# Prologue task order and PSUM bank assignment, tail of the feed-forward stage, and split of the final store

A Trainium2 kernel in raw Bass, reviewed for correctness before it was run.

## The reference

~~~python
import numpy as np
import jax
import jax.numpy as jnp
def _softmax(x, axis=-1):
    return jax.nn.softmax(x, axis=axis)
def _gelu(x):
    return jax.nn.gelu(x, approximate=True)
def _silu(x):
    return jax.nn.silu(x)
def _sigmoid(x):
    return jax.nn.sigmoid(x)
def _layernorm(x, axis=-1, eps=1e-05):
    m = jnp.mean(x, axis=axis, keepdims=True)
    v = jnp.var(x, axis=axis, keepdims=True)
    return (x - m) / jnp.sqrt(v + eps)
def _scatter_add(tgt, idx, src, axis=0):
    return tgt.at[idx].add(src)
def _segment_sum(src, seg, n):
    return jax.ops.segment_sum(src, seg, n)
kernel_name = 'mk_flamingo_gated_d1_seqx_r8_4ef6cb'
def setup_inputs(seed: int=0):
    np.random.seed(seed)
    _w = jnp.asarray
    def _rec_inputs():
        import jax
        import jax.numpy as jnp
        _rk = jax.random.key(seed)
        x = -0.0002928 + 1 * jax.random.normal(jax.random.fold_in(_rk, 1), (32, 128, 128), jnp.float32)
        _lenS = 128 - jax.random.randint(jax.random.fold_in(_rk, 7), (32,), 0, max(1, 128 // 4) + 1, jnp.int32)
        _lenS2 = 120 - jax.random.randint(jax.random.fold_in(_rk, 8), (32,), 0, max(1, 120 // 4) + 1, jnp.int32)
        _ctx_1024P = jax.random.normal(jax.random.fold_in(_rk, 11), (32, 16, 128), jnp.float32)
        _ctx_1024c = jax.random.dirichlet(jax.random.fold_in(_rk, 511), 0.3 * jnp.ones((16,), jnp.float32), (32, 120))
        _ctx_1024t = jnp.einsum('bsk,bkd->bsd', _ctx_1024c, _ctx_1024P)
        _ctx_1024t = _ctx_1024t * jax.lax.rsqrt(jnp.mean(jnp.square(_ctx_1024t)) + 1e-12) * 0.953939
        ctx_1024 = -1.39393e-06 + 0.999914 * (_ctx_1024t + 0.3 * jax.random.normal(jax.random.fold_in(_rk, 611), (32, 120, 128), jnp.float32))
        _validS = jnp.arange(128)[None, :] < _lenS[:, None]
        _validS2 = jnp.arange(120)[None, :] < _lenS2[:, None]
        _causal = jnp.tril(jnp.ones((128, 128), dtype=bool))
        mask_Bx1x1xS2_ik0 = jnp.where(jnp.broadcast_to(_validS2[:, None, None, :], (32, 1, 1, 120)), 0, 1).astype(jnp.int32)
        _g = jax.random.normal(jax.random.fold_in(_rk, 9001), (2, 1), jnp.float32)
        _g = jnp.sign(_g) * jnp.maximum(jnp.abs(_g), 1.0) + (_g == 0) * 1.0
        g_xattn = _g[0]
        g_ffn = _g[1]
        return (x, ctx_1024, mask_Bx1x1xS2_ik0, g_xattn, g_ffn)
    x, ctx_1024, mask_Bx1x1xS2_ik0, g_xattn, g_ffn = _rec_inputs()
    def _L0_xattn_setup():
        import jax, jax.numpy as jnp
        import numpy as np
        EMBED_DIM = 128
        NUM_HEADS = 16
        HEAD_DIM = EMBED_DIM // NUM_HEADS
        key = jax.random.key(seed)
        ks = jax.random.split(key, 10)
        B, Sq, Skv, D = (2, 256, 256, EMBED_DIM)
        query = jax.random.normal(ks[0], (B, Sq, D), dtype=jnp.float32)
        k_in = jax.random.normal(ks[1], (B, Skv, D), dtype=jnp.float32)
        v_in = jax.random.normal(ks[2], (B, Skv, D), dtype=jnp.float32)
        mask = jax.random.randint(ks[3], (B, 1, 1, Skv), 0, 2, dtype=jnp.int32)
        mask = mask.at[..., 0].set(1)
        s = 1.0 / np.sqrt(D)
        Wq = jax.random.normal(ks[4], (D, D), dtype=jnp.float32) * s
        Wk = jax.random.normal(ks[5], (D, D), dtype=jnp.float32) * s
        Wv = jax.random.normal(ks[6], (D, D), dtype=jnp.float32) * s
        bq = jax.random.normal(ks[7], (D,), dtype=jnp.float32) * 0.01
        bk = jax.random.normal(ks[8], (D,), dtype=jnp.float32) * 0.01
        bv = jax.random.normal(ks[9], (D,), dtype=jnp.float32) * 0.01
        return {'query': query, 'key': k_in, 'value': v_in, 'mask': mask, 'Wq': Wq, 'bq': bq, 'Wk': Wk, 'bk': bk, 'Wv': Wv, 'bv': bv}
    _L0_xattn_all = _L0_xattn_setup()
    _L0_xattn_in = {k: v for k, v in _L0_xattn_all.items() if k in ('Wq', 'bq', 'Wk', 'bk', 'Wv', 'bv')}
    del _L0_xattn_all
    def _L0_ffn_setup():
        import jax, jax.numpy as jnp
        import numpy as np
        EPS = 1e-08
        def _ternary_linear(x, w):
            alpha = jnp.mean(jnp.abs(w))
            w_t = jnp.sign(w) * (jnp.abs(w) > 0.5 * alpha).astype(w.dtype)
            w_q = w + jax.lax.stop_gradient(w_t - w)
            d = x.shape[-1]
            rms = jnp.sqrt(jnp.sum(x * x, axis=-1, keepdims=True)) / jnp.sqrt(jnp.asarray(d, x.dtype))
            x_norm = x / (rms + EPS)
            return jnp.einsum('bsd,fd->bsf', x_norm, w_q)
        key = jax.random.key(seed)
        k1, k2, k3 = jax.random.split(key, 3)
        d_model, d_ff = (128, 512)
        B, S = (4, 512)
        x = jax.random.normal(k1, (B, S, d_model), dtype=jnp.float32)
        w_up = jax.random.normal(k2, (d_ff, d_model), dtype=jnp.float32) * 0.02
        w_down = jax.random.normal(k3, (d_model, d_ff), dtype=jnp.float32) * 0.02
        return {'x': x, 'w_up': w_up, 'w_down': w_down}
    _L0_ffn_all = _L0_ffn_setup()
    _L0_ffn_in = {k: v for k, v in _L0_ffn_all.items() if k in ('w_up', 'w_down')}
    del _L0_ffn_all
    return {'x': x, 'ctx_1024': ctx_1024, 'mask_Bx1x1xS2_ik0': mask_Bx1x1xS2_ik0, 'g_xattn': g_xattn, 'g_ffn': g_ffn, 'L0_xattn_Wq': _L0_xattn_in['Wq'], 'L0_xattn_bq': _L0_xattn_in['bq'], 'L0_xattn_Wk': _L0_xattn_in['Wk'], 'L0_xattn_bk': _L0_xattn_in['bk'], 'L0_xattn_Wv': _L0_xattn_in['Wv'], 'L0_xattn_bv': _L0_xattn_in['bv'], 'L0_ffn_w_up': _L0_ffn_in['w_up'], 'L0_ffn_w_down': _L0_ffn_in['w_down']}
def reference(x, ctx_1024, mask_Bx1x1xS2_ik0, g_xattn, g_ffn, L0_xattn_Wq, L0_xattn_bq, L0_xattn_Wk, L0_xattn_bk, L0_xattn_Wv, L0_xattn_bv, L0_ffn_w_up, L0_ffn_w_down):
    import jax
    import jax.numpy as jnp
    def _L0_xattn_ref(query, key, value, mask, Wq, bq, Wk, bk, Wv, bv):
        import jax, jax.numpy as jnp
        import numpy as np
        EMBED_DIM = 128
        NUM_HEADS = 16
        HEAD_DIM = EMBED_DIM // NUM_HEADS
        B, Sq, D = query.shape
        Skv = key.shape[1]
        H, hd = (NUM_HEADS, HEAD_DIM)
        Q = (query @ Wq.T + bq).reshape(B, Sq, H, hd).transpose(0, 2, 1, 3)
        K = (key @ Wk.T + bk).reshape(B, Skv, H, hd).transpose(0, 2, 1, 3)
        V = (value @ Wv.T + bv).reshape(B, Skv, H, hd).transpose(0, 2, 1, 3)
        scale = jnp.sqrt(jnp.asarray(hd, dtype=jnp.float32))
        scores = jnp.einsum('bhqd,bhkd->bhqk', Q, K) / scale
        scores = jnp.where(mask == 0, -jnp.inf, scores)
        attn = jax.nn.softmax(scores, axis=-1)
        out = jnp.einsum('bhqk,bhkd->bhqd', attn, V)
        out = out.transpose(0, 2, 1, 3).reshape(B, Sq, H * hd)
        return out
    def _L0_ffn_ref(x, w_up, w_down):
        import jax, jax.numpy as jnp
        import numpy as np
        EPS = 1e-08
        def _ternary_linear(x, w):
            alpha = jnp.mean(jnp.abs(w))
            w_t = jnp.sign(w) * (jnp.abs(w) > 0.5 * alpha).astype(w.dtype)
            w_q = w + jax.lax.stop_gradient(w_t - w)
            d = x.shape[-1]
            rms = jnp.sqrt(jnp.sum(x * x, axis=-1, keepdims=True)) / jnp.sqrt(jnp.asarray(d, x.dtype))
            x_norm = x / (rms + EPS)
            return jnp.einsum('bsd,fd->bsf', x_norm, w_q)
        h = jax.nn.gelu(_ternary_linear(x, w_up), approximate=False)
        return _ternary_linear(h, w_down)
    x = x + jnp.tanh(g_xattn[0]) * _L0_xattn_ref(_layernorm(x, axis=-1), ctx_1024, ctx_1024, mask_Bx1x1xS2_ik0, L0_xattn_Wq, L0_xattn_bq, L0_xattn_Wk, L0_xattn_bk, L0_xattn_Wv, L0_xattn_bv)
    x = x + jnp.tanh(g_ffn[0]) * _L0_ffn_ref(_layernorm(x, axis=-1), L0_ffn_w_up, L0_ffn_w_down)
    return x
_drawn_inputs = setup_inputs
def setup_inputs(seed=0):
    import zlib
    import numpy as np
    out = dict(_drawn_inputs(seed))
    spreads = {}
    factors = {'L0_xattn_bq': 25.237, 'L0_xattn_bk': 64.0, 'L0_xattn_bv': 7.142}
    for name, (base, spread) in spreads.items():
        noise = np.random.default_rng([zlib.crc32(name.encode()), seed]).standard_normal(out[name].shape)
        drawn = base * np.exp(spread * noise) if base else spread * noise
        out[name] = jnp.asarray(drawn.astype(out[name].dtype))
    for name, factor in factors.items():
        out[name] = (out[name] * factor).astype(out[name].dtype)
    return out
~~~

## The kernel before

This version passed the check below.

Parts that the change does not touch are left out, as marked.

~~~python
from contextlib import ExitStack
import concourse.bass as bass
from concourse import mybir
F32 = mybir.dt.float32
F32R = mybir.dt.float32r
BF16 = mybir.dt.bfloat16
I32 = mybir.dt.int32
ALU = mybir.AluOpType
ACT = mybir.ActivationFunctionType
AX = mybir.AxisListType
B, S, D = 32, 128, 128
KV = 120
H, HD = 16, 8
F = 512
NB = 4
QUADS = B // NB
G, J = 4, 4
C = 4
FC = F // 128
FS = 3
LN_EPS = 1e-5
RMS_EPS = 1e-8
SCALE = float(HD) ** -0.5
VC = 32
def flamingo_kernel(nc, x, context, mask, g_xattn, g_ffn, wq, bq, wk, bk, wv, bv, w_up, w_down, out):
    ctx = ExitStack()
    with ctx:
        def sb(name, shape, dt=F32):
            return ctx.enter_context(nc.sbuf_tensor(name, shape, dt))
        def psum(name, shape):
            return ctx.enter_context(nc.psum_tensor(name, shape, F32))
        def sem(name):
            return ctx.enter_context(nc.semaphore(name))
# ... lines 34 to 215 left out
        rinv_ok = sem("rinv_ok")
        res_ok = sem("res_ok")
        st_out = sem("st_out")
        EXP0, O0, X20 = 2, 1, 1
        GELU0, SUM0, MEANSQ0, FT0, RES0 = FC, 1, 1, 1, 1
        up_banks = ps_s + ps_st
        XT, CT, QP, KP, VP = "x", "context", "Q", "K", "V"
        QR = ["Q's rows 0", "Q's rows 1", "Q's rows 2", "Q's rows 3"]
        KR = ["K's rows 0", "K's rows 1", "K's rows 2", "K's rows 3"]
        tasks_at = {(0, 0): (XT,), (0, 1): (CT, QP), (0, 2): (KP,), (0, 3): (QR[0],),
                    (1, 0): (KR[0],), (1, 1): (KR[1],), (1, 2): (KR[2],), (1, 3): (KR[3],),
                    (2, 0): (QR[1],), (2, 1): (QR[2],), (2, 2): (QR[3],), (3, 3): (VP,)}
        bank_of = {XT: ps_p[1], CT: ps_p[0], QP: ps_p[1], KP: ps_p[0], QR[0]: ps_p[1], KR[0]: ps_p[0],
                   KR[1]: ps_p[1], KR[2]: ps_p[0], KR[3]: ps_p[1], QR[1]: ps_p[0], QR[2]: ps_p[1],
                   QR[3]: ps_p[0], VP: ps_p[0]}
        first_tasks = (XT, CT, QP, KP, VP, *KR, *QR)
        first_bank_of = dict(zip(first_tasks, (ps_p[0], ps_p[1], ps_st[0], ps_st[1], ps_o, ps_p[0], ps_p[1],
                                               ps_s[0], ps_s[1], ps_st[0], ps_st[1], ps_t, ps_o)))
        SEGMENTS = (slice(0, B + 1 - 2 * NB), slice(B + 1 - 2 * NB, B + 1 - NB), slice(B + 1 - NB, B + 1))
        block = ctx.enter_context(nc.Block())
        def quads(eng, step):
            with eng.Fori(0, QUADS // 2 - 1) as it:
                for par in range(2):
                    step(it, par, 2)
            step(QUADS // 2 - 1, 0, 1)
            step(QUADS // 2 - 1, 1, 0)
        def quads_deep(eng, step):
            with eng.Fori(0, QUADS // 2 - 2) as it:
                for par in range(2):
                    step(it, par, 3)
            for last in range(4):
                step(QUADS // 2 - 2 + last // 2, last % 2, 3 - last)
        @block.sync
        def _(sp):
            def load_x(q, par):
                sp.dma_start(xs[:, bass.ds(q * NB + 1, NB), :], x[bass.ds(q * NB, NB)].rearrange("b s d -> s b d")) \
                    .then_inc(ld_x[par], 16)
            sp.dma_start(mask_rows[:], mask).then_inc(ld_masks, 16)
# ... lines 254 to 277 left out
            def spread(rows, width, slots, done, half):
                n = NB // 2 * width
                for j in range(J):
                    sp.dma_start(slots[half][32 * j:32 * j + 32, :, j].rearrange("p g b s -> p g (b s)").bitcast(F32),
                                 rows[32 * j:32 * j + 32, :, half * n:(half + 1) * n].bitcast(F32)) \
                        .then_inc(done[half], 16)
            def spread_quad(q, par, first=False):
                if first:
                    sp.wait_ge(pad_ok, 1)
                k_flat = k_rows[par][:].rearrange("p g b k -> p g (b k)")
                sp.wait_ge(krows_ok, G * (q + 1))
                spread(k_flat, KV, k_slots, kslots_ok, 0)
                if first:
                    sp.wait_ge(pad_ok, 2)
                sp.wait_ge(qrows_ok, G * (q + 1))
                spread(q_rows[par], S, q_slots, qslots_ok, 0)
                if first:
                    sp.wait_ge(pad_ok, 3)
                else:
                    sp.wait_ge(s_ps, G * NB * q)
                spread(k_flat, KV, k_slots, kslots_ok, 1)
                if first:
                    sp.wait_ge(pad_ok, 4)
                else:
                    sp.wait_ge(st_ps, G * NB * q)
                spread(q_rows[par], S, q_slots, qslots_ok, 1)
            spread_quad(0, 0, first=True)
            def step(k, par, ahead):
                q = 2 * k + par
                if ahead == 2:
                    sp.wait_ge(invalid_ok, q + 2)
                    load_mask(q + 2)
                    sp.wait_ge(ct_ps, q + 1)
                    load_context(q + 2, par)
                    load_x(q + 2, par)
                if ahead:
                    spread_quad(q + 1, 1 - par)
            quads(sp, step)
            with sp.Fori(0, QUADS) as q:
                sp.wait_ge(res_ok, RES0 + NB * (q + 1))
                sp.dma_start(out[bass.ds(q * NB, NB)].rearrange("b s d -> s b d"),
                             xs[:, bass.ds(q * NB + 1, NB), :]).then_inc(st_out, 16)
            sp.wait_ge(st_out, 16 * QUADS)
        @block.gpsimd
        def _(pool):
            pool.memset(ident[:], 0.0).then_inc(ident_zero, 1)
            pool.wait_ge(ident_zero, 1)
            pool.affine_select(out=ident[:], in_=ident[:], compare_op=ALU.not_equal, fill=1.0, base=0,
                               pattern=[[-1, 128]], channel_multiplier=1).then_inc(ident_ok, 1)
            pool.memset(ones[:], 1.0).then_inc(ones_ok, 1)
            pool.memset(minus_half[:], -0.5).then_inc(power_ok, 1)
            pool.memset(half[:], 0.5).then_inc(power_ok, 1)
# ... lines 330 to 339 left out
            def add_bias(q):
                pool.wait_ge(xn_ok, NB * (q + 1))
                pool.tensor_tensor(xs[:, bass.ds(q * NB + 1, NB), :], xs[:, bass.ds(q * NB + 1, NB), :],
                                   gated_bias[:].rearrange("p (o n) -> p o n", o=1).to_broadcast([S, NB, D]),
                                   ALU.add).then_inc(xb_ok, 1)
            pool.wait_ge(valid_ok, 1)
            diagonals(0)
            pool.wait_ge(power_ok, 3)
            deviations(0)
            pool.memset(k_slots[0][:].bitcast(F32), 0.0).then_inc(pad_ok, 1)
            diagonals(1)
            pool.memset(q_slots[0][:].bitcast(F32), 0.0).then_inc(pad_ok, 1)
            pool.memset(k_slots[1][:].bitcast(F32), 0.0).then_inc(pad_ok, 1)
            deviations(1)
            pool.memset(q_slots[1][:].bitcast(F32), 0.0).then_inc(pad_ok, 1)
            pool.wait_ge(gbias_ok, 1)
            add_bias(0)
            pool.memset(v_blocks[1], 0.0).then_inc(vzero_ok, 1)
            add_bias(1)
            def roots(n):
                cols = SEGMENTS[n]
# ... lines 361 to 374 left out
            def low_parts(q, par):
                for c in range(FS):
                    pool.wait_ge(hhi_ok, FS * q + c + 1)
                    pool.tensor_tensor(h_lo[par][:, c, :], act_h[par][:, c, :], h_hi[par][:, c, :].bitcast(F32),
                                       ALU.subtract).then_inc(hlo_ok, 1)
            low_parts(0, 0)
            roots(2)
            low_parts(1, 1)
            def stage(k, par, ahead):
                q = 2 * k + par
                pool.wait_ge(meansq_ok, MEANSQ0 + q + 1)
# ... lines 386 to 392 left out
        def _(act):
# ... lines 394 to 402 left out
            for n in range(3):
                act.wait_ge(wt_ps, n + 1)
                if n < 2:
                    act.activation(w_t[:, n, :], ps_s[n % 2][:, 0:D], ACT.Copy).then_inc(wt_ok, 1)
                else:
                    act.wait_ge(tanh_ok, 1)
                    act.activation(w_t[:, n, :], ps_s[n % 2][:, 0:D], ACT.Copy, scale=tanh_g[:, 0:1]) \
                        .then_inc(wt_ok, 1)
            def evacuate(task, q, par, bank):
                if task == XT:
                    act.wait_ge(xt_ps, q + 1)
                    act.activation(xn_t[:], bank[:], ACT.Copy).then_inc(xt_ok, 1)
                elif task == CT:
                    act.wait_ge(ct_ps, q + 1)
                    act.activation(context_t[:].rearrange("p b k -> p (b k)"), bank[:, 0:NB * KV], ACT.Copy) \
                        .then_inc(ct_ok, 1)
                elif task == QP:
                    act.wait_ge(q_ps, q + 1)
                    act.activation(q_hi[:], bank[:], ACT.Identity, bias=q_bias[:, 0:1]).then_inc(qhi_ok, 1)
                elif task == KP:
                    act.wait_ge(k_ps, q + 1)
                    act.activation(k_hi[:], bank[:, 0:NB * KV], ACT.Identity, bias=k_bias[:, 0:1]) \
                        .then_inc(khi_ok, 1)
                elif task in KR:
                    g = KR.index(task)
                    act.wait_ge(krows_ps, G * q + g + 1)
                    act.activation(k_rows[par][:, g].rearrange("p b k -> p (b k)"), bank[:, 0:NB * KV], ACT.Copy) \
                        .then_inc(krows_ok, 1)
                elif task in QR:
                    g = QR.index(task)
                    act.wait_ge(qrows_ps, G * q + g + 1)
                    act.activation(q_rows[par][:, g, :], bank[:], ACT.Copy).then_inc(qrows_ok, 1)
            act.wait_ge(ld_bias, 48)
            for task in (XT, CT, QP, KP, KR[0], KR[2], QR[0], QR[2]):
                evacuate(task, 0, 0, first_bank_of[task])
            act.activation(att_t[:], ident[:, 0:1].to_broadcast([128, 2 * S]).rearrange("p (a b) -> p a b", a=2),
                           ACT.Identity, bias=1.0, scale=0.0).then_inc(o_ok, O0)
            def high_part(q):
                act.wait_ge(yt_ps, q + 1)
                act.activation(y_hi[:], ps_p[0][:], ACT.Copy).then_inc(yhi_ok, 1)
            def step(k, par, ahead):
                q = 2 * k + par
                for b in range(NB):
                    t = NB * q + b
                    if ahead == 0 and b == 3:
                        for n, dst in enumerate((wu_t[:], wd_t[:].rearrange("p c d -> p (c d)"))):
                            act.wait_ge(ternt_ps, n + 1)
                            act.activation(dst, ps_p[n][:], ACT.Copy).then_inc(ternt_ok, 1)
                    for g in range(G):
                        act.wait_ge(st_ps, G * t + g + 1)
                        act.activation(probs[:, g].rearrange("p j s -> p (j s)"), ps_st[g % 2][0:KV, :], ACT.Exp,
                                       scale=SCALE).then_inc(exp_ok, 1)
                        if ahead:
# ... lines 456 to 476 left out
            square(0, 0)
            def stage(k, par, ahead):
                q = 2 * k + par
                if ahead:
# ... lines 481 to 485 left out
                act.wait_ge(down_ps, q + 1)
                act.activation(ffn_t[:], ps_o[:], ACT.Copy, scale=tanh_g[:, 1:2]).then_inc(ft_ok, 1)
            quads(act, stage)
        @block.tensor
        def _(pe):
            def warm_up(n):
                for _ in range(n):
                    pe.matmul(ps_p[1][:, 0:128], ident[:], ident[:], start=True, stop=True)
            pe.wait_ge(ident_ok, 1)
            warm_up(3)
            pe.wait_ge(maskf_ok, 1)
            pe.transpose(ps_o[0:KV, 0:B], mask_rows_f[:], ident[0:B, 0:B]).then_inc(maskt_ps, 1)
            pe.wait_ge(valid_ok, 1)
            pe.wait_ge(ones_ok, 1)
            pe.matmul(ps_t[0:KV, 0:B], ones[0:KV, 0:KV], valid[:], start=True, stop=True).then_inc(count_ps, 1)
            warm_up(6)
            pe.wait_ge(ld_w, 48)
            for n in range(3):
                if n == 2:
                    pe.wait_ge(wt_ok, 1)
                pe.transpose(ps_s[n % 2][:, 0:D], w_raw[:, n, :], ident[:]).then_inc(wt_ps, 1)
            warm_up(3)
            def prepare(task, k, par, first=False):
                q = 2 * k + par
                bank = (first_bank_of if first else bank_of)[task]
                if task == XT:
                    pe.wait_ge(xn_ok, NB * (q + 1))
                    for b in range(NB):
                        mm = pe.transpose(bank[:, b * S:(b + 1) * S], xn[:, b, :], ident[:])
                    mm.then_inc(xt_ps, 1)
                elif task == CT:
                    if not first:
                        pe.wait_ge(v_ok, (G + 2) * q)
                    pe.wait_ge(fill_ok, NB * (q + 1) + 1)
                    pe.wait_ge(ld_ctx[par], 16 * (k + 1))
                    for b in range(NB):
                        mm = pe.matmul(bank[:, b * KV:(b + 1) * KV], context_in[:, par, b, :], fill[:, b, :],
                                       start=True, stop=True)
                    mm.then_inc(ct_ps, 1)
                elif task == QP:
                    if first:
                        pe.wait_ge(wt_ok, 3)
                    pe.wait_ge(xt_ok, q + 1)
                    pe.matmul(bank[:], w_t[:, 0, :], xn_t[:], start=True, stop=True).then_inc(q_ps, 1)
                elif task == KP:
                    pe.wait_ge(ct_ok, q + 1)
                    pe.matmul(bank[:, 0:NB * KV], w_t[:, 1, :], context_t[:].rearrange("p b k -> p (b k)"),
                              start=True, stop=True).then_inc(k_ps, 1)
                elif task == VP:
                    pe.wait_ge(ct_ok, q + 1)
                    if not first:
                        pe.wait_ge(qrows_ok, G * (q + 1))
                    for b in range(NB):
                        mm = pe.matmul(bank[0:KV, b * D:(b + 1) * D], context_t[:, b, :], w_t[:, 2, :],
                                       start=True, stop=True)
                    mm.then_inc(v_ps, 1)
                elif task in KR:
                    g = KR.index(task)
                    if g == 0:
                        pe.wait_ge(sel_ok, 1)
                        pe.wait_ge(khi_ok, q + 1)
                        pe.wait_ge(klo_ok, q + 1)
                    elif not first:
                        if g == 1:
                            pe.wait_ge(qrows_ok, G * q + 1)
                        else:
                            pe.wait_ge(krows_ok, G * q + g - 1)
                    pe.matmul(bank[:, 0:NB * KV], select["k_hi_sel"][:, g, :], k_hi[:], start=True, stop=False)
                    pe.matmul(bank[:, 0:NB * KV], select["k_lo_sel"][:, g, :], k_lo[:], start=False, stop=True) \
                        .then_inc(krows_ps, 1)
                else:
                    g = QR.index(task)
                    if g == 0:
                        pe.wait_ge(sel_ok, 1)
                        pe.wait_ge(qhi_ok, q + 1)
                        pe.wait_ge(qlo_ok, q + 1)
                    if first:
                        if g == 3:
                            pe.wait_ge(v_ok, G + 2)
                    elif g == 3:
                        pe.wait_ge(qrows_ok, G * q + 2)
                    elif g:
                        pe.wait_ge(krows_ok, G * q + g + 2)
                    pe.matmul(bank[:], select["q_hi_sel"][:, g, :], q_hi[:], start=True, stop=False)
                    pe.matmul(bank[:], select["q_lo_sel"][:, g, :], q_lo[:], start=False, stop=True) \
                        .then_inc(qrows_ps, 1)
            def scores(t, b, par, g, first=False):
                if g >= 2 or not first:
                    pe.wait_ge(max_ok, G * t + g - 1)
                pe.matmul(ps_s[g % 2][:, 0:J * KV], q_rows[par][:, g, b * S:(b + 1) * S],
                          k_slots[b // 2][:, g, :, b % 2, :], start=True, stop=True).then_inc(s_ps, 1)
            def shifted(t, b, par, g):
                pe.wait_ge(exp_ok, EXP0 + G * t + g - 1)
                pe.wait_ge(max_ok, G * t + g + 1)
                bank = ps_st[g % 2][0:KV, :]
                pe.matmul(bank, k_rows[par][:, g, b, :], q_slots[b // 2][:, g, :, b % 2, :], start=True, stop=False)
                for j in range(J):
                    mm = pe.matmul(bank[:, j * S:(j + 1) * S],
                                   neg_max[:, b % 2, J * g + j:J * g + j + 1].to_broadcast([S, KV]),
                                   ident_b[:], start=False, stop=(j == J - 1))
                mm.then_inc(st_ps, 1)
            def products(t, q, b, par, g):
                pe.wait_ge(exp_ok, EXP0 + G * t + g + 1)
                if g == 0:
                    pe.wait_ge(o_ok, O0 + t)
                    if b == 0:
                        pe.wait_ge(v_ok, (G + 2) * (q + 1))
                half_of = slice(0, S) if g < 3 else slice(S, 2 * S)
                for j in range(J):
                    mm = pe.matmul(ps_o[32 * j:32 * j + 32, half_of], v_blocks[par][:, b, J * g + j, :],
                                   probs[:, g, j, :], start=(g in (0, 3)), stop=(g in (2, 3)))
                if g == 3:
                    mm.then_inc(o_ps, 1)
            def turn_back(t):
                pe.wait_ge(o_ok, O0 + t)
                pe.wait_ge(x2_ok, X20 + t)
                for n in range(2):
                    mm = pe.transpose(ps_t[:, n * S:(n + 1) * S], att_t[:, n, :], ident[:])
                mm.then_inc(t_ps, 1)
            for task in first_tasks:
                prepare(task, 0, 0, first=True)
            pe.wait_ge(krows_ok, G)
            warm_up(14)
            pe.wait_ge(qrows_ok, G)
            pe.wait_ge(kslots_ok[0], 16 * J)
            for g in range(G):
                scores(0, 0, 0, g, first=True)
                warm_up(1)
            pe.wait_ge(ident_b_ok, 1)
            pe.wait_ge(share_ok, 1)
            def turn_y(q):
                pe.wait_ge(y_ok, NB * (q + 1))
                for b in range(NB):
                    mm = pe.transpose(ps_p[0][:, b * S:(b + 1) * S], y[:, b, :], ident[:])
                mm.then_inc(yt_ps, 1)
            def step(k, par, ahead):
                q = 2 * k + par
                for b in range(NB):
                    t = NB * q + b
                    if ahead == 0 and b == 0:
                        pe.wait_ge(abs_ok, 2)
                        pe.matmul(ps_p[1][:, 0:2], ones[:], abs_sum[:], start=True, stop=True).then_inc(abs_ps, 1)
                    if b % 2 == 0:
                        pe.wait_ge(qslots_ok[b // 2], 16 * J * (q + 1))
                    for g in range(G):
# ... lines 631 to 648 left out
                        if ahead == 0 and (b, g) == (2, 3):
                            pe.wait_ge(tern_ok, 2)
                            for n in range(2):
                                for c in range(FC):
                                    mm = pe.transpose(ps_p[n][:, c * 128:(c + 1) * 128],
                                                      tern[:, n, c * 128:(c + 1) * 128], ident[:])
                                mm.then_inc(ternt_ps, 1)
                        if ahead == 0 and (b, g) == (3, 1):
                            pe.wait_ge(ternt_ok, 2)
                            turn_y(0)
# ... lines 659 to 661 left out
            def up(q):
                pe.wait_ge(yhi_ok, q + 1)
                pe.wait_ge(ylo_ok, q + 1)
                for c in range(FC):
                    w = wu_t[:, c * 128:(c + 1) * 128]
                    pe.wait_ge(gelu_ok, FC * q + c + 1)
                    pe.matmul(up_banks[c][:], w, y_hi[:], start=True, stop=False)
                    pe.matmul(up_banks[c][:], w, y_lo[:], start=False, stop=True).then_inc(up_ps, 1)
            def sum_squares(b, par):
                return pe.matmul(ps_p[1][:, b:b + 1], square_sum[:, par, b * S:(b + 1) * S],
                                 ones[:, 0:1], start=True, stop=True)
            def down(q, par):
                pe.wait_ge(ft_ok, FT0 + q)
                for c in range(FS, FC):
                    pe.wait_ge(gelu_ok, GELU0 + FC * q + c + 1)
                    pe.matmul(ps_o[:], wd_t[:, c, :].bitcast(F32), act_h[par][:, c, :], start=(c == FS), stop=False)
                pe.wait_ge(sqsum_ok, SUM0 + q + 1)
                pe.wait_ge(meansq_ok, MEANSQ0 + q)
                for c in range(FS):
                    pe.wait_ge(hhi_ok, FS * q + c + 1)
                    pe.matmul(ps_o[:], wd_t[:, c, :], h_hi[par][:, c, :], start=False, stop=False)
                    pe.wait_ge(hlo_ok, FS * q + c + 1)
                    mm = pe.matmul(ps_o[:], wd_t[:, c, :], h_lo[par][:, c, :], start=False, stop=(c == FS - 1))
                    if c < FS - 1:
                        sum_squares(c, par)
                mm.then_inc(down_ps, 1)
                for b in range(FS - 1, NB):
                    mm = sum_squares(b, par)
                mm.then_inc(ssq_ps, 1)
            def turn_out(q):
                pe.wait_ge(ft_ok, FT0 + q + 1)
                pe.wait_ge(res_ok, RES0 + NB * q)
                for b in range(NB):
                    mm = pe.transpose(ps_t[:, b * D:(b + 1) * D], ffn_t[:, b * S:(b + 1) * S], ident[:])
                mm.then_inc(back_ps, 1)
            up(0)
            turn_back(B)
            turn_y(1)
            def stage(k, par, ahead):
                q = 2 * k + par
                if ahead:
                    up(q + 1)
                if ahead == 2:
                    turn_y(q + 2)
                down(q, par)
                turn_out(q)
            quads(pe, stage)
        @block.vector
        def _(dve):
            dve.wait_ge(ld_masks, 16)
            dve.tensor_copy(mask_rows_f[:], mask_rows[:]).then_inc(maskf_ok, 1)
            def ahead_of(k, par, piece, q_before=True):
                q = 2 * k + par
                if piece == 0:
                    dve.wait_ge(ld_mask, 16 * (q + 1))
                    dve.tensor_scalar(invalid[:].rearrange("p b k -> p (b k)"), mask_in[:], 0.0, None, ALU.is_equal) \
                        .then_inc(invalid_ok, 1)
                elif piece == 1:
                    dve.wait_ge(ld_x[par], 16 * (k + 1))
                    for b in range(NB):
                        dve.bn_stats(stats[:, b, :], xs[:, q * NB + b + 1, :]).then_inc(stats_ok, 1)
                elif piece in (2, 3):
                    if q_before:
                        dve.wait_ge(xt_ps, q)
                        dve.wait_ge(ct_ps, q)
                    dve.wait_ge(invalid_ok, q + 1)
                    dve.wait_ge(stats_ok, NB * (q + 1))
                    for b in range(2 * piece - 4, 2 * piece - 2):
                        dve.wait_ge(diag_ok, NB * q + b + 1)
# ... lines 731 to 743 left out
            piece_at = {(1, 1): 0, (1, 2): 1, (1, 3): 2, (2, 0): 4, (2, 1): 3, (2, 2): 5, (2, 3): 6}
            def evacuate(task, q, par, bank):
                if task == QP:
                    dve.wait_ge(qhi_ok, q + 1)
# ... lines 748 to 755 left out
                elif task == VP:
# ... lines 757 to 759 left out
                    for g in range(G):
                        dve.tensor_tensor(v_store[par][0:KV, :, J * g:J * g + J, (g % 3) * HD:(g % 3 + 1) * HD],
                                          bank[0:KV].rearrange("p (b g j i) -> p b g j i", b=NB, g=G, j=J)[:, :, g],
                                          keep.rearrange("p (b o n) -> p b o n", o=1, n=1).to_broadcast([KV, NB, J, HD]),
                                          ALU.mult).then_inc(v_ok, 1)
                    dve.tensor_copy(bass.AP(v_store[par], 24, [[NB * H * VC, KV], [H * VC, NB], [J * VC + 1, 3], [VC, J]]),
                                    keep.rearrange("p (b o n) -> p b o n", o=1, n=1).to_broadcast([KV, NB, 3, J])) \
                        .then_inc(v_ok, 1)
                    dve.tensor_copy(v_blocks[par][:, :, 12:16, 24],
                                    keep.rearrange("p (b o) -> p b o", o=1).to_broadcast([KV, NB, J])) \
                        .then_inc(v_ok, 1)
            def maximum(t, b, g):
                dve.wait_ge(s_ps, G * t + g + 1)
# ... lines 773 to 775 left out
            def finish(t):
# ... lines 777 to 780 left out
                dve.reciprocal(inv_den[:, 0:12].rearrange("p (a j) -> p a j", a=3),
                               first[:, :, 24:27].rearrange("p j a -> p a j")).then_inc(den_ok, 1)
                dve.reciprocal(inv_den[:, 12:16], second[:, :, 24]).then_inc(den_ok, 1)
                dve.wait_ge(den_ok, 2 * t + 1)
# ... lines 785 to 792 left out
                dve.wait_ge(att_ok, 2 * t + 2)
                dve.tensor_tensor(xs[:, t, :], xs[:, t, :], att[:], ALU.add).then_inc(x2_ok, 1)
            def measure(t):
                dve.bn_stats(stats2[:, t], xs[:, t, :]).then_inc(stats2_ok, 1)
            dve.wait_ge(maskt_ps, 1)
            dve.tensor_scalar(valid[:], ps_o[0:KV, 0:B], 0.0, None, ALU.not_equal).then_inc(valid_ok, 1)
            dve.memset(var2[:], 0.0).then_inc(fill_ok, 1)
            ahead_of(0, 0, 1)
            dve.wait_ge(count_ps, 1)
            dve.tensor_scalar(valid_n[:], ps_t[0:KV, 0:B], 1.0, None, ALU.max).then_inc(count_ok, 1)
            dve.wait_ge(stats_ok, NB)
            ahead_of(0, 0, 4)
            dve.wait_ge(count_ok, 1)
            dve.reciprocal(valid_share[:], valid_n[:]).then_inc(count_ok, 1)
            dve.wait_ge(count_ok, 2)
            dve.wait_ge(valid_ok, 1)
            dve.tensor_tensor(valid_share[:], valid_share[:], valid[:], ALU.mult).then_inc(share_ok, 1)
            ahead_of(0, 0, 0)
            ahead_of(0, 0, 5)
            ahead_of(0, 0, 6)
            dve.wait_ge(share_ok, 1)
            ahead_of(0, 0, 2, q_before=False)
            ahead_of(0, 0, 3, q_before=False)
            dve.wait_ge(sel_zero, 4)
            dve.wait_ge(ident_ok, 1)
            parts = {"q_hi_sel": (0, 1), "q_lo_sel": (2, 3), "k_hi_sel": (0, 2), "k_lo_sel": (1, 3)}
            for n, cs in parts.items():
                for c in cs:
                    last = dve.tensor_copy(
                        select[n][:].rearrange("p g (j c i) -> p g j c i", j=J, c=C)[:, :, :, c, :],
                        ident[:].rearrange("p (g j i) -> p g j i", g=G, j=J))
            last.then_inc(sel_ok, 1)
            evacuate(QP, 0, 0, first_bank_of[QP])
            evacuate(KP, 0, 0, first_bank_of[KP])
            evacuate(VP, 0, 0, first_bank_of[VP])
            for g in (1, 3):
                dve.wait_ge(krows_ps, g + 1)
                dve.tensor_copy(k_rows[0][:, g].rearrange("p b k -> p (b k)"), first_bank_of[KR[g]][:, 0:NB * KV]) \
                    .then_inc(krows_ok, 1)
            for g in (1, 3):
                dve.wait_ge(qrows_ps, g + 1)
                dve.tensor_copy(q_rows[0][:, g, :], first_bank_of[QR[g]][:]).then_inc(qrows_ok, 1)
            dve.wait_ge(tanh_ok, 1)
            dve.wait_ge(ld_bias, 48)
            dve.tensor_scalar(gated_bias[:], v_bias[:], tanh_g[:, 0:1], None, ALU.mult).then_inc(gbias_ok, 1)
            dve.tensor_copy(ident_b[:], ident[:]).then_inc(ident_b_ok, 1)
            for piece in range(5):
                ahead_of(0, 1, piece)
            dve.memset(inv_den[:], 0.0).then_inc(exp_ok, EXP0)
            dve.memset(mean_gap[:], 0.0).then_inc(gelu_ok, GELU0)
            dve.memset(xs[:, 0, :], 0.0).then_inc(x2_ok, X20)
            for g in range(2):
                maximum(0, 0, g)
            ahead_of(0, 1, 5)
            ahead_of(0, 1, 6)
            for g in range(2, G):
                maximum(0, 0, g)
            dve.wait_ge(x2_ok, X20)
            raws = [wu_raw[:].rearrange("p c d -> p (c d)"), wd_raw[:]]
            def weight_sums():
                dve.wait_ge(ld_ffn, 32)
                for n in range(2):
                    dve.tensor_reduce(abs_sum[:, n:n + 1], raws[n], AX.X, ALU.add, apply_absolute_value=True) \
                        .then_inc(abs_ok, 1)
            def weights_below():
                dve.wait_ge(abs_ps, 1)
                dve.tensor_scalar(thresh[:], ps_p[1][:, 0:2], 1.0 / (F * D), 0.5, ALU.mult, ALU.mult).then_inc(thresh_ok, 1)
                dve.tensor_scalar(neg_thresh[:], ps_p[1][:, 0:2], 1.0 / (F * D), -0.5, ALU.mult, ALU.mult) \
                    .then_inc(thresh_ok, 1)
                dve.wait_ge(thresh_ok, 2)
# ... lines 863 to 897 left out
            def low_part(q):
                dve.wait_ge(yhi_ok, q + 1)
                dve.tensor_tensor(y_lo[:], ps_p[0][:], y_hi[:].bitcast(F32), ALU.subtract).then_inc(ylo_ok, 1)
            def step(k, par, ahead):
                q = 2 * k + par
# ... lines 903 to 945 left out
            dve.memset(thresh[:], 0.0).then_inc(sqsum_ok, SUM0)
            dve.memset(rms_inv[:], 0.0).then_inc(res_ok, RES0)
            dve.memset(mean_sq[:], 0.0).then_inc(meansq_ok, MEANSQ0)
            dve.memset(neg_thresh[:], 0.0).then_inc(ft_ok, FT0)
# ... lines 950 to 966 left out
            moments_of(2)
            dve.wait_ge(yt_ps, 2)
            norm(2)
            add_squares(0, 0)
            scales_of(2)
            high_parts(1, 1)
            low_part(2)
            add_squares(1, 1)
            dve.wait_ge(scale2_ok, 3)
            def stage(k, par, ahead):
                q = 2 * k + par
                dve.wait_ge(ssq_ps, q + 1)
                dve.tensor_scalar(mean_sq[:], ps_p[1][:, 0:NB], 1.0 / F, None, ALU.mult) \
                    .then_inc(meansq_ok, 1)
                if ahead == 3:
                    dve.wait_ge(yt_ps, q + 3)
                    norm(q + 3)
                if ahead >= 2:
                    high_parts(q + 2, par)
                dve.wait_ge(rmse_ok, q + 1)
                dve.reciprocal(rms_inv[:], rms_eps[:]).then_inc(rinv_ok, 1)
                dve.wait_ge(rinv_ok, q + 1)
                dve.wait_ge(back_ps, q + 1)
                for b in range(NB):
                    dve.scalar_tensor_tensor(out=xs[:, q * NB + b + 1, :], in0=ps_t[:, b * D:(b + 1) * D],
                                             scalar=rms_inv[:, b:b + 1], in1=xs[:, q * NB + b + 1, :],
                                             op0=ALU.mult, op1=ALU.add).then_inc(res_ok, 1)
                if ahead == 3:
                    low_part(q + 3)
                if ahead >= 2:
                    add_squares(q + 2, par)
            quads_deep(dve, stage)
_INS = ["x", "ctx_1024", "mask_Bx1x1xS2_ik0", "g_xattn", "g_ffn", "L0_xattn_Wq", "L0_xattn_bq", "L0_xattn_Wk",
        "L0_xattn_bk", "L0_xattn_Wv", "L0_xattn_bv", "L0_ffn_w_up", "L0_ffn_w_down"]
def kernel(**inputs):
    import numpy as np
    import concourse.bacc as bacc
    from concourse.bass_utils import run_bass_kernel_spmd
    nc = bacc.Bacc("TRN2", target_bir_lowering=False, num_devices=1)
    arrays, args = {}, []
    for name in _INS:
# ... lines 1008 to 1011 left out
        args.append(nc.dram_tensor(f"in_{name}", a.shape, mybir.dt.from_np(a.dtype), kind="ExternalInput").ap())
    out = nc.dram_tensor("out_0", (B, S, D), F32, kind="ExternalOutput").ap()
# ... lines 1014 to 1017 left out
~~~

## The change

The change shortens both ends of the kernel. At the start, the context and key path runs before the query path, the V projection moves behind the row selections into a freed PSUM bank, and quad 1's fill work moves behind the first score maxima. At the end, the last quad's sums of squares are computed ahead of its down-projection, its mean square is taken before quad 6's residual, and its output is stored in two halves so that the first half leaves earlier.

~~~diff
--- before.py
+++ after.py
@@ -227,11 +227,11 @@
                     (2, 0): (QR[1],), (2, 1): (QR[2],), (2, 2): (QR[3],), (3, 3): (VP,)}
         bank_of = {XT: ps_p[1], CT: ps_p[0], QP: ps_p[1], KP: ps_p[0], QR[0]: ps_p[1], KR[0]: ps_p[0],
                    KR[1]: ps_p[1], KR[2]: ps_p[0], KR[3]: ps_p[1], QR[1]: ps_p[0], QR[2]: ps_p[1],
                    QR[3]: ps_p[0], VP: ps_p[0]}
-        first_tasks = (XT, CT, QP, KP, VP, *KR, *QR)
-        first_bank_of = dict(zip(first_tasks, (ps_p[0], ps_p[1], ps_st[0], ps_st[1], ps_o, ps_p[0], ps_p[1],
-                                               ps_s[0], ps_s[1], ps_st[0], ps_st[1], ps_t, ps_o)))
+        first_tasks = (CT, XT, KP, QP, *KR, *QR, VP)
+        first_bank_of = dict(zip(first_tasks, (ps_p[1], ps_p[0], ps_st[1], ps_st[0], ps_p[0], ps_p[1],
+                                               ps_s[0], ps_s[1], ps_st[0], ps_st[1], ps_t, ps_o, ps_p[0])))
         SEGMENTS = (slice(0, B + 1 - 2 * NB), slice(B + 1 - 2 * NB, B + 1 - NB), slice(B + 1 - NB, B + 1))
         block = ctx.enter_context(nc.Block())
         def quads(eng, step):
             with eng.Fori(0, QUADS // 2 - 1) as it:
@@ -312,13 +312,17 @@
                     load_x(q + 2, par)
                 if ahead:
                     spread_quad(q + 1, 1 - par)
             quads(sp, step)
-            with sp.Fori(0, QUADS) as q:
+            with sp.Fori(0, QUADS - 1) as q:
                 sp.wait_ge(res_ok, RES0 + NB * (q + 1))
                 sp.dma_start(out[bass.ds(q * NB, NB)].rearrange("b s d -> s b d"),
                              xs[:, bass.ds(q * NB + 1, NB), :]).then_inc(st_out, 16)
-            sp.wait_ge(st_out, 16 * QUADS)
+            for b in (B - NB, B - NB // 2):
+                sp.wait_ge(res_ok, RES0 + b + NB // 2)
+                sp.dma_start(out[b:b + NB // 2].rearrange("b s d -> s b d"), xs[:, b + 1:b + 1 + NB // 2, :]) \
+                    .then_inc(st_out, 16)
+            sp.wait_ge(st_out, 16 * (QUADS + 1))
         @block.gpsimd
         def _(pool):
             pool.memset(ident[:], 0.0).then_inc(ident_zero, 1)
             pool.wait_ge(ident_zero, 1)
@@ -346,10 +350,10 @@
             diagonals(0)
             pool.wait_ge(power_ok, 3)
             deviations(0)
             pool.memset(k_slots[0][:].bitcast(F32), 0.0).then_inc(pad_ok, 1)
+            pool.memset(q_slots[0][:].bitcast(F32), 0.0).then_inc(pad_ok, 1)
             diagonals(1)
-            pool.memset(q_slots[0][:].bitcast(F32), 0.0).then_inc(pad_ok, 1)
             pool.memset(k_slots[1][:].bitcast(F32), 0.0).then_inc(pad_ok, 1)
             deviations(1)
             pool.memset(q_slots[1][:].bitcast(F32), 0.0).then_inc(pad_ok, 1)
             pool.wait_ge(gbias_ok, 1)
@@ -432,9 +436,9 @@
                     g = QR.index(task)
                     act.wait_ge(qrows_ps, G * q + g + 1)
                     act.activation(q_rows[par][:, g, :], bank[:], ACT.Copy).then_inc(qrows_ok, 1)
             act.wait_ge(ld_bias, 48)
-            for task in (XT, CT, QP, KP, KR[0], KR[2], QR[0], QR[2]):
+            for task in (CT, XT, KP, QP, KR[0], KR[2], QR[0], QR[2]):
                 evacuate(task, 0, 0, first_bank_of[task])
             act.activation(att_t[:], ident[:, 0:1].to_broadcast([128, 2 * S]).rearrange("p (a b) -> p a b", a=2),
                            ACT.Identity, bias=1.0, scale=0.0).then_inc(o_ok, O0)
             def high_part(q):
@@ -503,12 +507,13 @@
             for n in range(3):
                 if n == 2:
                     pe.wait_ge(wt_ok, 1)
                 pe.transpose(ps_s[n % 2][:, 0:D], w_raw[:, n, :], ident[:]).then_inc(wt_ps, 1)
-            warm_up(3)
             def prepare(task, k, par, first=False):
                 q = 2 * k + par
                 bank = (first_bank_of if first else bank_of)[task]
+                if first and task in (KP, QP):
+                    pe.wait_ge(wt_ok, 3)
                 if task == XT:
                     pe.wait_ge(xn_ok, NB * (q + 1))
                     for b in range(NB):
                         mm = pe.transpose(bank[:, b * S:(b + 1) * S], xn[:, b, :], ident[:])
@@ -522,19 +527,19 @@
                         mm = pe.matmul(bank[:, b * KV:(b + 1) * KV], context_in[:, par, b, :], fill[:, b, :],
                                        start=True, stop=True)
                     mm.then_inc(ct_ps, 1)
                 elif task == QP:
-                    if first:
-                        pe.wait_ge(wt_ok, 3)
                     pe.wait_ge(xt_ok, q + 1)
                     pe.matmul(bank[:], w_t[:, 0, :], xn_t[:], start=True, stop=True).then_inc(q_ps, 1)
                 elif task == KP:
                     pe.wait_ge(ct_ok, q + 1)
                     pe.matmul(bank[:, 0:NB * KV], w_t[:, 1, :], context_t[:].rearrange("p b k -> p (b k)"),
                               start=True, stop=True).then_inc(k_ps, 1)
                 elif task == VP:
                     pe.wait_ge(ct_ok, q + 1)
-                    if not first:
+                    if first:
+                        pe.wait_ge(krows_ok, G)
+                    else:
                         pe.wait_ge(qrows_ok, G * (q + 1))
                     for b in range(NB):
                         mm = pe.matmul(bank[0:KV, b * D:(b + 1) * D], context_t[:, b, :], w_t[:, 2, :],
                                        start=True, stop=True)
@@ -559,10 +564,9 @@
                         pe.wait_ge(sel_ok, 1)
                         pe.wait_ge(qhi_ok, q + 1)
                         pe.wait_ge(qlo_ok, q + 1)
                     if first:
-                        if g == 3:
-                            pe.wait_ge(v_ok, G + 2)
+                        pass
                     elif g == 3:
                         pe.wait_ge(qrows_ok, G * q + 2)
                     elif g:
                         pe.wait_ge(krows_ok, G * q + g + 2)
@@ -603,10 +607,9 @@
                     mm = pe.transpose(ps_t[:, n * S:(n + 1) * S], att_t[:, n, :], ident[:])
                 mm.then_inc(t_ps, 1)
             for task in first_tasks:
                 prepare(task, 0, 0, first=True)
-            pe.wait_ge(krows_ok, G)
-            warm_up(14)
+            warm_up(13)
             pe.wait_ge(qrows_ok, G)
             pe.wait_ge(kslots_ok[0], 16 * J)
             for g in range(G):
                 scores(0, 0, 0, g, first=True)
@@ -669,26 +672,31 @@
                     pe.matmul(up_banks[c][:], w, y_lo[:], start=False, stop=True).then_inc(up_ps, 1)
             def sum_squares(b, par):
                 return pe.matmul(ps_p[1][:, b:b + 1], square_sum[:, par, b * S:(b + 1) * S],
                                  ones[:, 0:1], start=True, stop=True)
-            def down(q, par):
+            def down(q, par, last=False):
                 pe.wait_ge(ft_ok, FT0 + q)
                 for c in range(FS, FC):
                     pe.wait_ge(gelu_ok, GELU0 + FC * q + c + 1)
                     pe.matmul(ps_o[:], wd_t[:, c, :].bitcast(F32), act_h[par][:, c, :], start=(c == FS), stop=False)
                 pe.wait_ge(sqsum_ok, SUM0 + q + 1)
                 pe.wait_ge(meansq_ok, MEANSQ0 + q)
+                if last:
+                    for b in range(NB):
+                        mm = sum_squares(b, par)
+                    mm.then_inc(ssq_ps, 1)
                 for c in range(FS):
                     pe.wait_ge(hhi_ok, FS * q + c + 1)
                     pe.matmul(ps_o[:], wd_t[:, c, :], h_hi[par][:, c, :], start=False, stop=False)
                     pe.wait_ge(hlo_ok, FS * q + c + 1)
                     mm = pe.matmul(ps_o[:], wd_t[:, c, :], h_lo[par][:, c, :], start=False, stop=(c == FS - 1))
-                    if c < FS - 1:
+                    if c < FS - 1 and not last:
                         sum_squares(c, par)
                 mm.then_inc(down_ps, 1)
-                for b in range(FS - 1, NB):
-                    mm = sum_squares(b, par)
-                mm.then_inc(ssq_ps, 1)
+                if not last:
+                    for b in range(FS - 1, NB):
+                        mm = sum_squares(b, par)
+                    mm.then_inc(ssq_ps, 1)
             def turn_out(q):
                 pe.wait_ge(ft_ok, FT0 + q + 1)
                 pe.wait_ge(res_ok, RES0 + NB * q)
                 for b in range(NB):
@@ -702,9 +710,9 @@
                 if ahead:
                     up(q + 1)
                 if ahead == 2:
                     turn_y(q + 2)
-                down(q, par)
+                down(q, par, last=(ahead == 0))
                 turn_out(q)
             quads(pe, stage)
         @block.vector
         def _(dve):
@@ -807,13 +815,13 @@
             dve.wait_ge(count_ok, 2)
             dve.wait_ge(valid_ok, 1)
             dve.tensor_tensor(valid_share[:], valid_share[:], valid[:], ALU.mult).then_inc(share_ok, 1)
             ahead_of(0, 0, 0)
-            ahead_of(0, 0, 5)
-            ahead_of(0, 0, 6)
             dve.wait_ge(share_ok, 1)
             ahead_of(0, 0, 2, q_before=False)
             ahead_of(0, 0, 3, q_before=False)
+            ahead_of(0, 0, 5)
+            ahead_of(0, 0, 6)
             dve.wait_ge(sel_zero, 4)
             dve.wait_ge(ident_ok, 1)
             parts = {"q_hi_sel": (0, 1), "q_lo_sel": (2, 3), "k_hi_sel": (0, 2), "k_lo_sel": (1, 3)}
             for n, cs in parts.items():
@@ -821,33 +829,38 @@
                     last = dve.tensor_copy(
                         select[n][:].rearrange("p g (j c i) -> p g j c i", j=J, c=C)[:, :, :, c, :],
                         ident[:].rearrange("p (g j i) -> p g j i", g=G, j=J))
             last.then_inc(sel_ok, 1)
+            evacuate(KP, 0, 0, first_bank_of[KP])
             evacuate(QP, 0, 0, first_bank_of[QP])
-            evacuate(KP, 0, 0, first_bank_of[KP])
-            evacuate(VP, 0, 0, first_bank_of[VP])
             for g in (1, 3):
                 dve.wait_ge(krows_ps, g + 1)
                 dve.tensor_copy(k_rows[0][:, g].rearrange("p b k -> p (b k)"), first_bank_of[KR[g]][:, 0:NB * KV]) \
                     .then_inc(krows_ok, 1)
             for g in (1, 3):
                 dve.wait_ge(qrows_ps, g + 1)
                 dve.tensor_copy(q_rows[0][:, g, :], first_bank_of[QR[g]][:]).then_inc(qrows_ok, 1)
+            evacuate(VP, 0, 0, first_bank_of[VP])
             dve.wait_ge(tanh_ok, 1)
             dve.wait_ge(ld_bias, 48)
             dve.tensor_scalar(gated_bias[:], v_bias[:], tanh_g[:, 0:1], None, ALU.mult).then_inc(gbias_ok, 1)
             dve.tensor_copy(ident_b[:], ident[:]).then_inc(ident_b_ok, 1)
-            for piece in range(5):
-                ahead_of(0, 1, piece)
+            ahead_of(0, 1, 0)
+            ahead_of(0, 1, 1)
+            dve.wait_ge(stats_ok, 2 * NB)
+            ahead_of(0, 1, 4)
             dve.memset(inv_den[:], 0.0).then_inc(exp_ok, EXP0)
             dve.memset(mean_gap[:], 0.0).then_inc(gelu_ok, GELU0)
             dve.memset(xs[:, 0, :], 0.0).then_inc(x2_ok, X20)
             for g in range(2):
                 maximum(0, 0, g)
+            dve.wait_ge(xt_ps, 1)
             ahead_of(0, 1, 5)
             ahead_of(0, 1, 6)
             for g in range(2, G):
                 maximum(0, 0, g)
+            ahead_of(0, 1, 2)
+            ahead_of(0, 1, 3)
             dve.wait_ge(x2_ok, X20)
             raws = [wu_raw[:].rearrange("p c d -> p (c d)"), wd_raw[:]]
             def weight_sums():
                 dve.wait_ge(ld_ffn, 32)
@@ -972,21 +985,26 @@
             high_parts(1, 1)
             low_part(2)
             add_squares(1, 1)
             dve.wait_ge(scale2_ok, 3)
-            def stage(k, par, ahead):
-                q = 2 * k + par
+            def mean_squares(q):
                 dve.wait_ge(ssq_ps, q + 1)
                 dve.tensor_scalar(mean_sq[:], ps_p[1][:, 0:NB], 1.0 / F, None, ALU.mult) \
                     .then_inc(meansq_ok, 1)
+            def stage(k, par, ahead):
+                q = 2 * k + par
+                if ahead:
+                    mean_squares(q)
                 if ahead == 3:
                     dve.wait_ge(yt_ps, q + 3)
                     norm(q + 3)
                 if ahead >= 2:
                     high_parts(q + 2, par)
                 dve.wait_ge(rmse_ok, q + 1)
                 dve.reciprocal(rms_inv[:], rms_eps[:]).then_inc(rinv_ok, 1)
                 dve.wait_ge(rinv_ok, q + 1)
+                if ahead == 1:
+                    mean_squares(q + 1)
                 dve.wait_ge(back_ps, q + 1)
                 for b in range(NB):
                     dve.scalar_tensor_tensor(out=xs[:, q * NB + b + 1, :], in0=ps_t[:, b * D:(b + 1) * D],
                                              scalar=rms_inv[:, b:b + 1], in1=xs[:, q * NB + b + 1, :],
~~~

## The check

The check is the build for the chip, then a run in the instruction-level simulator with its race detector on. The run must end, and the outputs must be finite and agree with the reference within bounds. The ways it can end:

A. it passes
B. a data race: two accesses to the same memory (SBUF, PSUM or DRAM) that nothing orders, a PSUM bank conflict among them
C. a semaphore race: a wait that different increments can meet, or an increment or clear that is not ordered with a wait and can change what the wait sees
D. deadlock or hang: instructions wait on each other for ever, whether the build finds the cycle, the simulator stops, or the run times out
E. NaN or inf turns up in an output or on the way
F. wrong values: finite, but they differ from the reference by more than the check allows
G. a read of memory that was never written or still holds another tile's data, or an access out of bounds
H. the build refuses the kernel: no space, an operand or instruction that the hardware rules do not allow, or a check of the builder such as low-precision accumulation
I. the chip stops the program with an error

## The review, before the run

**PSUM banks in the prologue**
- CT uses `ps_p[1]`, where only `warm_up` wrote before it. KR[1] reuses the bank after KP's wait on `ct_ok`.
- XT uses `ps_p[0]`. KR[0] reuses it after QP's wait on `xt_ok`.
- KP uses `ps_st[1]` and QR[1] overwrites it. KR[0] has already waited `khi_ok` and `klo_ok`, so both readers are done.
- QP uses `ps_st[0]` and QR[0] overwrites it after `qhi_ok` and `qlo_ok`.
- KR[2] and KR[3] use `ps_s`, last holding weight transposes. The hoisted `wt_ok >= 3` on KP covers them.
- QR[2] uses `ps_t`. Its count reader precedes the fills in DVE order, and CT waited `fill_ok`.
- QR[3] uses `ps_o`, last read for `valid`, and PE waited `valid_ok`. VP has left this bank, so dropping the `v_ok` wait is sound.
- VP uses `ps_p[0]` behind `krows_ok >= G`. All four increments are needed to reach 4, so KR[0]'s read is over. The same wait covers `warm_up(13)` on `ps_p[1]`, which KR[1] used.
- The next writer of `ps_p[0]` is CT of quad 1, which waits `v_ok >= 6`. VP's evacuation gives 4 + 1 + 1 = 6.

**Order between engines**
- PE runs CT, XT, KP, QP, KR0–3, QR0–3, VP. ACT and DVE evacuate in matching order.
- DVE reaches VP only after `qrows_ps` 4, which PE produces before VP. No cycle.
- `pad_ok` still counts k0, q0, k1, q1, which is what SP expects.

**Quad 1 pieces on DVE**
- Piece 2 used to supply the `stats_ok` wait for piece 4 and the `xt_ps` wait for piece 5. Both are now explicit: `dve.wait_ge(stats_ok, 2 * NB)` and `dve.wait_ge(xt_ps, 1)`.
- The moment buffers are not rewritten early. DVE has passed `qhi_ok`, which follows quad 0's `xn_ok`.
- Fills of quad 1 come after four maxima. Those need only the first four scores, which need no quad 1 data.
- Pool's `deviations(1)` needs piece 4, which is ahead of the maxima, so `pad_ok` 4 arrives.

**Tail**
- PE's `last` is true only for q = 7. It waits `sqsum_ok` 9 and `meansq_ok` 8, writes four columns of `ps_p[1]` and increments `ssq_ps` to 8.
- The early `ssq_ps` no longer says that the `h_hi` and `h_lo` reads are over. No `high_parts` or `low_parts` follows quad 7, so nothing relies on that.
- DVE in stage 6 waits `ssq_ps` 8 before residual 6. PE reaches `down(7)` through `turn_out(6)`, which needs `res_ok` 25, given by stage 5. Only `turn_out(7)` needs residual 6, and it comes later. No cycle.
- `mean_sq` is rewritten after `rmse_ok` 7, so Pool has read it. Pool rewrites `rms_eps` only after `meansq_ok` 9, which DVE gives after `rinv_ok` 7.
- Each quad still gets exactly one `mean_squares`: 0–6 at stage start, 7 inside stage 6.

**Stores**
- The loop stores seven quads, then two halves. The halves wait `res_ok` 31 and 33; RES0 = 1 plus 30 and 32 residuals matches.
- Slots are 29:31 and 31:33 of 33. `st_out` ends at 16 × 9 = 144, as waited.

**Least trust: `rms_inv`**
Residual 6 reads `rms_inv` as a scalar, and the next DVE datapath instruction is `dve.reciprocal(rms_inv[:], rms_eps[:])` of stage 7. Before, `rmse_ok` 8 followed a mean square issued after residual 6, so the semaphore chain ordered the two. Now that mean square precedes residual 6, and only DVE program order remains.

This is a write after a read on one in-order engine. The Trainium skill's VectorE page names read-after-write as the unsafe same-engine case and says that a DRAIN normally holds the next op until the pipe empties. The write should therefore follow the reads. A detector that demands a semaphore even here would report it.

Arithmetic, layouts and dtypes are unchanged. The left-out Pool code and pieces 4–6 are inferred from their waits.

A 0.70, B 0.17, C 0.03, D 0.04, E 0.01, F 0.02, G 0.01, H 0.01, I 0.01
Forecast: A

## The result

The version failed with a data race.

~~~text
RaceCondition: Single-core race (core 0)
WRITE(rms_inv) without proper synchronization with prior op READ(rms_inv) which is DVE instruction #724, but this WRITE is only synchronized with DVE instructions through #723.
Prior Instruction I-4138 : DVE TensorScalarPtr wait:S[back_ps]>=7 out=[dt.float32@xs_set+3200:[[4224, 128], [1, 128]]] in=[dt.float32@ps_t_set:[[512, 128], [1, 128]], dt.float32@rms_inv_set:[[4, 128], [1, 1]], dt.float32@xs_set+3200:[[4224, 128], [1, 128]]] op0=AluOpType.mult reverse0=False op1=AluOpType.add reverse1=False apply_transpose=False is_tensor_scalar_addr=False is_scalar_tensor_tensor=True is_tensor_tensor_scan=False negate_second_output=False  update:S[res_ok]++1
Current Instruction I-4143 : DVE Reciprocal wait:S[rmse_ok]>=8 out=[dt.float32@rms_inv_set:[[4, 128], [1, 4]]] in=[dt.float32@rms_eps_set:[[4, 128], [1, 4]]]  update:S[rinv_ok]++1
~~~

## The repair

A later version passed the same check. Against the failing version:

~~~diff
--- before.py
+++ after.py
@@ -994,18 +994,20 @@
                 q = 2 * k + par
                 if ahead:
                     mean_squares(q)
                 if ahead == 3:
                     dve.wait_ge(yt_ps, q + 3)
                     norm(q + 3)
                 if ahead >= 2:
                     high_parts(q + 2, par)
                 dve.wait_ge(rmse_ok, q + 1)
+                if ahead == 0:
+                    dve.wait_ge(res_ok, RES0 + NB * q)
                 dve.reciprocal(rms_inv[:], rms_eps[:]).then_inc(rinv_ok, 1)
                 dve.wait_ge(rinv_ok, q + 1)
                 if ahead == 1:
                     mean_squares(q + 1)
                 dve.wait_ge(back_ps, q + 1)
                 for b in range(NB):
                     dve.scalar_tensor_tensor(out=xs[:, q * NB + b + 1, :], in0=ps_t[:, b * D:(b + 1) * D],
                                              scalar=rms_inv[:, b:b + 1], in1=xs[:, q * NB + b + 1, :],
                                              op0=ALU.mult, op1=ALU.add).then_inc(res_ok, 1)
~~~

## Why

**The hazard.** Each DVE `stage` writes `rms_inv` once with `dve.reciprocal(rms_inv[:], rms_eps[:])`. Its four `scalar_tensor_tensor` residuals then read it as `scalar=rms_inv[:, b:b + 1]`. The next stage's reciprocal overwrites the same buffer, so it must come after those four reads. No semaphore was ever dedicated to that edge.

**Before the change.** The edge was carried indirectly. Stage q + 1 began with the `mean_sq` write, which stands after residual q in DVE order. Its `meansq_ok` increment let Pool run (`pool.wait_ge(meansq_ok, MEANSQ0 + q + 1)`), and `rmse_ok` followed. The lines that increment `rmse_ok` are left out, so that link is inferred. Meeting `dve.wait_ge(rmse_ok, q + 1)` therefore implied, as the detector counts it, that the `mean_sq` write and every DVE instruction ahead of it was done.

**After the change.** Two lines move the last `mean_sq` write across residual 6:
- `if ahead:` before `mean_squares(q)` drops it from stage 7.
- `if ahead == 1:` before `mean_squares(q + 1)` puts it in stage 6, ahead of the residual loop.

DVE order then becomes reciprocal 6, `mean_squares(7)`, residual 6 for b = 0 to 3, reciprocal 7. The wait for `rmse_ok` 8 now vouches only for `mean_squares(7)` and what precedes it. The residuals come later and are not covered.

**The message, counted out.**
- The read waits `S[back_ps]>=7`. The code waits `q + 1`, so q = 6.
- Its output is `xs_set+3200`. 3200 / 128 = slot 25 = 6 * 4 + 0 + 1, so b = 0.
- The write waits `S[rmse_ok]>=8`, so q = 7.
- "only synchronized with DVE instructions through #723" against a read at #724 fits: the DVE instruction just before residual 6, b = 0, is `mean_squares(7)`.

Only this transition is affected. In stages 1 to 6 the `mean_squares(q)` that feeds the reciprocal still stands at the start of the stage, after residual q − 1.

`turn_out(7)` does wait `res_ok` 1 + 28 = 29, but it orders PE and not the reciprocal.

**The repair.** The lines are `if ahead == 0:` and `dve.wait_ge(res_ok, RES0 + NB * q)`. `ahead` is 0 only in stage 7, where the threshold is 1 + 4 * 7 = 29. The opening memset gives 1 and residuals 0 to 6 give 28, so 29 is reached exactly when residual 6, b = 3, completes. All four reads are then finished before the write.

This is a cure: it puts a real completion edge between the reads and the write. It adds no deadlock, because all the increments it needs come from DVE instructions that stand before it in program order.

**What has no part in it.** The prologue order, the new bank map, the moved Pool memset, the split store and the early sums of squares in `down` stay as they were in the passing version. The repair touches none of them.

**Not settled.** One message does not give the detector's full rule for two accesses on one engine. It shows that program order alone did not satisfy it here.

## On a chip

Harm is possible but not shown. The Trainium skill's VectorE page says a next op that is not held can start before the earlier one has finished, and by its model reciprocal 7 is not held, assuming all its SBUF operands start at partition 0 as the code suggests; but the page measures only stale reads after a write, not an early write overtaking a scalar read. The closest pair is residual 6, b = 3, and the reciprocal right behind it, and nothing shown says whether that write can land before the scalar has been read.

## The review in hindsight

The review named the cause and chose another letter. Under "Least trust" it found the buffer, the two instructions and the lost chain: "Now that mean square precedes residual 6, and only DVE program order remains." It even wrote that "A detector that demands a semaphore even here would report it", then gave B 0.17 and forecast A.

The step that went wrong is: "This is a write after a read on one in-order engine ... The write should therefore follow the reads." It took the pipeline flush to order the pair, and the forecast rested on the detector accepting issue order. The page it cited carries the opposite caveat: the DRAIN is no data-visibility fence, and an op that is not held starts earlier.

The code also pointed the other way. The kernel makes DVE wait on its own increments where one DVE op depends on another, as in `dve.wait_ge(rinv_ok, q + 1)` right after the reciprocal and `dve.wait_ge(count_ok, 2)` in the prologue. An edge that had lost its only semaphore chain stood out against that practice, although both examples are reads after a write. Since the check ran with a race detector on, the missing edge deserved more weight than an argument about hardware timing.

The other closed suspicions held as far as the check shows: the repaired version differs only at this place and passes.

## What to carry to other kernels

When an instruction is hoisted, list every edge that its old position carried, including those between other instructions on its own engine. In this check a DVE increment vouched for the instruction that carries it and the DVE instructions before that one; anything it is moved ahead of drops out. For a one-slot buffer rewritten each trip, find the wait that proves the last reader finished, and do not accept same-engine program order in its place, since the detector refused it here.
